# A change to a kernel

A Trainium2 kernel in raw Bass. Each change is traced through the code before it is run; then its result is given, and at the end why.

## The inputs

From the reference program:

~~~python
kernel_name = 'mk_early_fusion_embed_d1_tok_img256_r4_ad0d34'
~~~

The reference program's inputs, by name, type and shape:

~~~text
x: float32 [8, 64, 128, 128]
x_txt: int32 [8, 77]
itok_BS_0_4999: int32 [8, 77]
fside_BS_outcomes: float32 [8, 77]
fside_BS_delta_ts: float32 [8, 77]
L0_tok_W_q: float32 [64, 64]
L0_tok_W_k: float32 [64, 64]
L0_tok_W_v: float32 [64, 64]
L0_tok_W_o1: float32 [64, 16]
L0_tok_b_o1: float32 [16]
L0_tok_ln_g: float32 [16]
L0_tok_ln_b: float32 [16]
L0_tok_W_o2: float32 [16, 16]
L0_tok_b_o2: float32 [16]
L0_txt_h_qa: float32 [5000, 64]
L0_txt_h_v: float32 [2000, 64]
L0_txt_h_r: float32 [1250, 64]
L0_txt_E_type_w: float32 [3, 16]
L0_txt_W_o: float32 [1]
L0_txt_W_delta: float32 [1]
L0_txt_W_proj_w: float32 [64, 82]
L0_txt_W_proj_b: float32 [64]
L0_txt_ln_gamma: float32 [64]
L0_txt_ln_beta: float32 [64]
L0_attn_Wk: float32 [64, 64]
L0_attn_Wq: float32 [64, 64]
L0_attn_Wv: float32 [64, 64]
L0_attn_Wlr: float32 [64, 1]
L0_attn_blr: float32 [1]
L0_attn_Ws: float32 [2, 64, 64]
L0_attn_bs: float32 [2, 64]
L0_ffn_router_w1: float32 [64, 32]
L0_ffn_router_b1: float32 [32]
L0_ffn_router_w2: float32 [32, 6]
L0_ffn_router_b2: float32 [6]
L0_ffn_expert_w1: float32 [6, 64, 64]
L0_ffn_expert_b1: float32 [6, 64]
L0_ffn_expert_w2: float32 [6, 64, 64]
L0_ffn_expert_b2: float32 [6, 64]
L0_ffn_expert_w3: float32 [6, 64, 64]
L0_ffn_expert_b3: float32 [6, 64]
~~~

## The kernel

This version passes the check below. Parts that the changes do not touch are left out, as marked.

~~~python
from contextlib import ExitStack
import concourse.bass as bass
import numpy as np
from concourse import mybir
F32 = mybir.dt.float32
BF16 = mybir.dt.bfloat16
I32 = mybir.dt.int32
U32 = mybir.dt.uint32
ALU = mybir.AluOpType
ACT = mybir.ActivationFunctionType
AX = mybir.AxisListType.X
P = 128
IMAGES, C, H, W = 8, 64, 128, 128
GRID = H // 4
CHUNKS = 8
POINTS = 8
HEADS = 8
DH = C // HEADS
HID = C // 4
SLOTS = IMAGES + 1
GROUP = 3
COLS = CHUNKS * C
PAIRS = CHUNKS // 2
TXT_B, TXT_L = 8, 77
TXT_CHUNKS = 5
TXT_ROWS = 5000
TYPE_DIM = 16
CAT = C + TYPE_DIM + 3
EXPERTS = 6
RH = 32
EPAIRS = EXPERTS // 2
LR, WD, MAX_ALR = 0.001, 0.01, 0.1
LN_EPS = 1e-5
RING = 4
PRIME = 8
GELU_C, GELU_A = 0.7978845608028654, 0.044715
ROUND = 8388608.0
RSQRT_SEED = 1597463007.0
EARLY = [("ident", 128), ("wq2", 128), ("wo1", 2 * HID), ("wo2", 128), ("wk2", 128), ("wv2", 128),
         ("bo1", 128), ("lng", 128), ("lnb", 128), ("bo2", 128), ("refw", 32), ("refpx", 16)]
LATE = [("mk", 128), ("mv", 128), ("mlr", 128), ("mq", 128), ("mw1", 128), ("mw2", 128), ("mw2t", 128),
# ... lines 42 to 46 left out
def columns(entries):
    at, where = 0, {}
    for name, n in entries:
        where[name] = (at, n)
        at += n
    return where, at
def build(nc, x_pairs, x_ref, early, late, txt_idx, txt_table, type_table, out):
    with ExitStack() as ctx:
        def sb(name, shape, dt=F32):
            return ctx.enter_context(nc.sbuf_tensor(name, shape, dt))
        def bank(name):
            return ctx.enter_context(nc.psum_tensor(name, [P, 512], F32))
        sems = {}
        def sem(name):
            if name not in sems:
                sems[name] = ctx.enter_context(nc.semaphore(name))
            return sems[name]
        w_early = sb("w_early", [P, columns(EARLY)[1]])
        w_late = sb("w_late", [P, columns(LATE)[1]])
        def par(name, rows=P):
            tile, entries = (w_early, EARLY) if name in dict(EARLY) else (w_late, LATE)
            at, n = columns(entries)[0][name]
            return tile[0:rows, at:at + n]
# ... lines 70 to 86 left out
        wts = sb("wts", [P, CHUNKS, POINTS * 4])
        row_next = sb("row_next", [P, CHUNKS * POINTS])
        row_base = sb("row_base", [P, 1])
        row = sb("row", [P, CHUNKS * POINTS], I32)
        stat = sb("stat", [P, 8, CHUNKS])
        var = sb("var", [P, 2, CHUNKS])
        rstd = sb("rstd", [P, 2, CHUNKS])
        newton = sb("newton", [P, 2, CHUNKS])
        seed = sb("seed", [P, 2, CHUNKS], I32)
        gath = sb("gath", [P, RING, POINTS, 4 * C])
        gathw = sb("gathw", [P, 2, 4, POINTS * C])
        smpT = sb("smpT", [P, 2, 512])
        qk = sb("qk", [P, POINTS * C])
        score = sb("score", [P, 2, POINTS, HEADS])
        prob = sb("prob", [P, 2, POINTS, HEADS])
        av = sb("av", [P, POINTS * C])
        ha = sb("ha", [P, 4, HEADS])
        ho = sb("ho", [P, C])
        h_all = sb("h_all", [P, SLOTS, COLS])
        q_all = sb("q_all", [P, SLOTS, COLS])
        T = {n: sb("t_" + n, [P, COLS]) for n in
# ... lines 108 to 120 left out
        sel_b = sb("sel_b", [18, EPAIRS * P], BF16)
        ring = gath[:, :, :, :].rearrange("p r a b -> p r (a b)")
        e1 = ring[:, 0, 0:2 * COLS].rearrange("p (k n) -> p k n", k=2)
        e2 = ring[:, 0, 2 * COLS:4 * COLS].rearrange("p (k n) -> p k n", k=2)
        e2r = ring[:, 1, 0:2 * COLS].rearrange("p (k n) -> p k n", k=2)
        rhT = sb("rhT", [2 * RH, 2, COLS])
        NE = CHUNKS * EXPERTS
# ... lines 128 to 149 left out
        params_in, txt_in, late_in, ready = sem("params_in"), sem("txt_in"), sem("late_in"), sem("ready")
        ref_in, ref_used = sem("ref_in"), sem("ref_used")
        gathered = [sem(f"gathered{k}") for k in range(RING)]
        txt_gathered, rows_txt = sem("txt_gathered"), sem("rows_txt")
        rows_a, rows_b = sem("rows_a"), sem("rows_b")
        issued_a, issued_b = sem("issued_a"), sem("issued_b")
        weighed, summed, smp_copied, kv_made = sem("weighed"), sem("summed"), sem("smp_copied"), sem("kv_made")
        scored, exped, attended = sem("scored"), sem("exped"), sem("attended")
        keys_read = sem("keys_read")
        qry_moved = sem("qry_moved")
        s_dve, s_act = sem("s_dve"), sem("s_act")
        def made(name):
            return sem("made_" + name)
        def read(name):
            return sem("read_" + name)
        AUX = ["qf", "off1", "qry", "u", "og", "k0", "off2", "z1", "v", "z2", "lr", "q", "k1t", "dk", "dz2t", "dz1t"]
        AUX_Q = [n for n in AUX if n in ("qf", "qry", "off1", "og", "off2")]
        AUX_B = ["u", "z1", "k0", "z2", "v", "lr", "q", "k1t", "dk", "dz2t", "dz1t"]
        bank_of = {n: b_aux[k % 3] for k, n in enumerate(AUX)}
        def user_before(name, order):
            k = order.index(name)
            same = [n for n in order if bank_of[n] is bank_of[name]]
            earlier = [n for n in same if order.index(n) < k]
            return (earlier[-1], True) if earlier else (same[-1], False)
        UNITS = 2 * EPAIRS
        GUNITS = GROUP * UNITS
        GROUPS = SLOTS // GROUP
        e1_bank, e2_bank, r_bank, y_bank = b_k, b_v, b_smp, b_g
        PE_WITHIN = {5: [("rt", 0)], 6: [("rt", 1)], 7: [("rt", 2)], 12: [("rh", 1)], 13: [("rh", 2)],
                     14: [("lg", 1), ("lg", 2)]}
        PE_ROUNDS = {0: [("z1", 0), ("z1", 1)], 1: [("z1", 2)], 2: [("z2", 0)], 3: [("z2", 1)], 4: [("z2", 2)],
                     10: [("u2", 0), ("u2", 1)], 11: [("rh", 0), ("u2", 2)], 12: [("lg", 0)]}
        ACT_ROUNDS = {0: [("sg1", 0)], 1: [("sg1", 1)], 2: [("sg1", 2)], 3: [("sg2", 0)], 4: [("sg2", 1)],
# ... lines 183 to 185 left out
        OWN_ROUNDS = {0: [("r3", 0)], 1: [("r48", 0)], 3: [("r3", 1)], 5: [("r48", 1)], 7: [("r48", 2)], 9: [("r3", 2)]}
        DVE_ROUNDS = {0: [("s1", 0)], 1: [("s1", 1)], 2: [("s1", 2)], 3: [("s2", 0)], 4: [("s2", 1)],
# ... lines 188 to 192 left out
        CAUX = [x for m in range(GUNITS) for x in PE_WITHIN.get(m, []) + PE_ROUNDS.get(m, [])]
        RAUX = [x for m in sorted(OWN_ROUNDS) for x in OWN_ROUNDS[m]]
# ... lines 195 to 198 left out
        CNAMES = ["z1", "z2", "rt", "u2", "rh", "lg", "r3", "r48"]
# ... lines 200 to 206 left out
        SG = [T[n] for n in ("sg1", "sg2", "lr")]
        SI = [T[n] for n in ("s1", "s2", "d2")]
        K1 = [T[n] for n in ("k1", "dp", "dz2")]
        RES = [T[n] for n in ("res", "dz1", "k1t")]
        UN = [T[n] for n in ("u", "k0", "uT")]
        def h_of(slot):
            return h_all[:, bass.ds(slot, 1), :].rearrange("p a n -> p (a n)")
        def q_of(slot):
            return q_all[:, bass.ds(slot, 1), :].rearrange("p a n -> p (a n)")
        def groups_loop(eng, one_group):
            with eng.Fori(0, GROUPS - 1) as g:
                one_group(g, True)
            one_group(GROUPS - 1, False)
        def phase3_sync(sp):
            with sp.Fori(0, SLOTS) as s:
                sp.wait_ge(y_done, s + (PRIME + 1))
                sp.dma_start(out[bass.ds(s, 1)].rearrange("a p n -> (a p) n"), h_of(s)).then_inc(stored, 16)
            sp.wait_ge(stored, 16 * SLOTS)
        def phase23_tensor(pe, keep_busy):
            ident = par("ident")
# ... lines 227 to 234 left out
            def c1(name, k, base):
# ... lines 236 to 247 left out
                elif name == "rt":
                    pe.wait_ge(sem("c_res_done"), n)
                    for j in range(PAIRS):
                        last = pe.transpose(dst[:, j * 128:(j + 1) * 128], RES[k][:, j * 128:(j + 1) * 128], ident)
                elif name == "u2":
                    pe.wait_ge(sem("c_normed"), n)
                    for j in range(PAIRS):
                        last = pe.transpose(dst[:, j * 128:(j + 1) * 128], UN[k][:, j * 128:(j + 1) * 128], ident)
                elif name == "rh":
                    pe.wait_ge(cread("u2"), n)
                    pe.sem_inc(sem("rh_started"), 1)
                    last = pe.matmul(dst[0:2 * RH, :], par("rw1"), q_of(slot), start=True, stop=True)
                elif name == "lg":
                    pe.wait_ge(cread("rh"), n)
                    for j in range(PAIRS):
                        last = pe.matmul(dst[:, j * 12:(j + 1) * 12], rhT[:, k % 2, j * 128:(j + 1) * 128],
                                         par("rw2", 2 * RH), start=True, stop=True)
                elif name == "r3":
                    pe.wait_ge(sem("c_rout_done"), n)
                    pe.sem_inc(sem("r3_started"), 1)
                    for c in range(CHUNKS):
                        col = (c % 2) * COLS + (c // 2) * 128
                        last = pe.transpose(dst[:, :].bitcast(BF16)[0:18, col:col + 128],
                                            rout3[:, k * CHUNKS + c, :], ident_b[:, :])
                elif name == "r48":
                    pe.wait_ge(sem("c_rout_done"), n)
                    pe.sem_inc(sem("r48_started"), 1)
                    last = pe.transpose(dst[0:NE, 0:P], rout[:, k, :], ident)
                last.then_inc(cmade(name), 1)
            def one_group(g, more):
                units = g * GUNITS + PRIME
                def l1(m):
                    k, p, b = m // UNITS, m % UNITS // 2, m % 2
                    pe.wait_ge(e1_done, units + m)
                    pe.matmul(e1_bank[:, :], ew1_half[:, b, p * P:(p + 1) * P], q_of(g * GROUP + k),
                              start=True, stop=True).then_inc(l1_made, 1)
                def l2(m):
                    k, p, b = m // UNITS, m % UNITS // 2, m % 2
                    pe.wait_ge(e1_done, units + (m + 1))
                    pe.wait_ge(e2_done, units + (m - 1))
                    pe.matmul(e2_bank[m % 2][:, :], par("ew2")[:, p * P:(p + 1) * P], e1[:, m % 2, :],
                              start=True, stop=True).then_inc(l2_made, 1)
                    if m % UNITS == 0:
                        pe.wait_ge(cread("r3"), g * GROUP + (k + PRIME + 1))
                    pe.wait_ge(e2r_done, units + m)
                    pe.matmul(r_bank[:, :], sel_b[:, p * P:(p + 1) * P], rout3T[:, k, b * COLS:(b + 1) * COLS],
                              start=True, stop=True).then_inc(r_made, 1)
                def l3(m):
# ... lines 296 to 301 left out
                    pe.wait_ge(e2r_done, units + (m + 1))
                    for j in range(PAIRS):
                        at = (2 * j + b) * C
                        last = pe.matmul(y_bank[:, at:at + C], e2r[:, m % 2, j * 128:(j + 1) * 128],
# ... lines 306 to 329 left out
        def phase3_scalar(act, chain, link, copy, sigmoid):
# ... lines 331 to 388 left out
            groups_loop(act, one_group)
        def phase23_vector(dve, steps, step, sync, link, bc, chunked, rsqrt_of, add_bias_sums):
            link(dve.memset(ew1_half[:, :, :], 0.0))
            for b in range(2):
                half = slice(b * C, (b + 1) * C)
                step(dve.tensor_copy(ew1_half[half, b, :], par("ew1")[half, :]))
            step(dve.tensor_copy(ident_b[:, :], par("ident")))
# ... lines 396 to 401 left out
            sync()
            dve.sem_inc(sem("grad_masked"), 1)
            dve.wait_ge(made("gsum"), 1)
            link(dve.tensor_copy(grad2[:, :], b_aux[0][:, 0:258]))
# ... lines 406 to 416 left out
            for k in range(2):
                for b in range(2):
                    half = slice(b * C, (b + 1) * C)
                    step(dve.tensor_copy(nw[half, k, half], npar[half, k * C:(k + 1) * C]))
            sync()
# ... lines 422 to 424 left out
            def pick(which, probs, best):
                link(dve.tensor_reduce(best, v3(probs), AX, ALU.max))
                link(dve.tensor_tensor(v3(key[:, :, :]), v3(probs), bc(best, EXPERTS), ALU.is_equal))
                link(dve.tensor_tensor(key[:, :, :], key[:, :, :],
                                       par("first").unsqueeze(1).broadcast_to([P, GROUP, NE]), ALU.mult))
                link(dve.tensor_reduce(top[:, 7, :], v3(key[:, :, :]), AX, ALU.max))
                link(dve.tensor_tensor(v3(hot[:, which, :, :]), v3(key[:, :, :]), bc(top[:, 7, :], EXPERTS),
                                       ALU.is_equal))
            def c1(name, k, base):
# ... lines 434 to 447 left out
                if name == "h2":
                    dve.wait_ge(cmade("rt"), n)
                    dve.tensor_tensor(h_of(slot), h_of(slot), cbank[("rt", k)][:, :], ALU.add).then_inc(cread("rt"), 1)
                    dve.wait_ge(cread("rt"), n)
                    dve.sem_inc(sem("mean_started"), 1)
                    link(dve.tensor_reduce(neg_mean[:, k, :], chunked(h_of(slot)), AX, ALU.add))
                    link(dve.tensor_scalar(neg_mean[:, k, :], neg_mean[:, k, :], -1.0 / C, None, ALU.mult))
                    dve.tensor_tensor(chunked(UN[k][:, :]), chunked(h_of(slot)), bc(neg_mean[:, k, :], C), ALU.add
                                      ).then_inc(sem("c_mean_done"), 1)
                if name == "var":
# ... lines 458 to 465 left out
                if name == "normal":
                    dve.tensor_tensor(chunked(UN[k][:, :]), chunked(UN[k][:, :]), bc(crstd[:, k, :], C), ALU.mult
                                      ).then_inc(sem("c_normed"), 1)
                if name == "lg":
# ... lines 470 to 472 left out
                if name == "shift":
                    dve.wait_ge(cread("lg"), base + (PRIME + GROUP))
                    link(dve.tensor_reduce(top[:, 0, :], v3(lg[:, :, :]), AX, ALU.max))
                    dve.tensor_tensor(v3(lg[:, :, :]), v3(lg[:, :, :]), bc(top[:, 0, :], EXPERTS), ALU.subtract
                                      ).then_inc(sem("c_lgx_done"), GROUP)
                if name == "best":
                    dve.wait_ge(sem("c_exp_done"), n)
                    link(dve.tensor_reduce(top[:, 0, :], v3(pe_[:, :, :]), AX, ALU.add))
                    link(dve.reciprocal(top[:, 1, :], top[:, 0, :]))
                    link(dve.tensor_tensor(v3(prb[:, :, :]), v3(pe_[:, :, :]), bc(top[:, 1, :], EXPERTS), ALU.mult))
                    pick(0, prb[:, :, :], top[:, 2, :])
                if name == "second":
# ... lines 485 to 489 left out
                if name == "weights":
# ... lines 491 to 493 left out
                    link(dve.tensor_tensor(top[:, 5, :], top[:, 5, :], top[:, 6, :], ALU.mult))
                    step(dve.tensor_tensor(v3(hot[:, 0, :, :]), v3(hot[:, 0, :, :]), bc(top[:, 6, :], EXPERTS), ALU.mult))
                    link(dve.tensor_tensor(v3(hot[:, 1, :, :]), v3(hot[:, 1, :, :]), bc(top[:, 5, :], EXPERTS), ALU.mult))
                    link(dve.tensor_tensor(rout[:, :, :], hot[:, 0, :, :], hot[:, 1, :, :], ALU.add))
                    part = lambda i: rout3[:, :, i * EXPERTS:(i + 1) * EXPERTS]
                    link(dve.tensor_copy(part(0), v3(rout[:, :, :])))
                    link(dve.tensor_tensor(v3(rest[:, :, :]), v3(rout[:, :, :]), part(0), ALU.subtract))
                    link(dve.tensor_copy(part(1), v3(rest[:, :, :])))
                    dve.tensor_tensor(part(2), v3(rest[:, :, :]), part(1), ALU.subtract
                                      ).then_inc(sem("c_rout_done"), GROUP)
            def one_group(g, more):
                dve.sem_clear(s_dve)
                steps[0] = 0
                units = g * GUNITS + PRIME
                for m in range(GUNITS + 2):
                    if 1 <= m <= GUNITS:
                        u = m - 1
                        dve.wait_ge(e2_done, units + (u + 1))
                        dve.wait_ge(r_made, units + (u + 1))
                        dve.wait_ge(l3_made, units + (u - 1))
                        dve.tensor_tensor(e2r[:, u % 2, :], e2[:, u % 2, :], r_bank[:, :], ALU.mult
                                          ).then_inc(e2r_done, 1)
                    if m >= 2 and (m - 1) % UNITS == 0:
                        k = (m - 2) // UNITS
                        dve.wait_ge(l3_made, units + (m - 1))
                        dve.tensor_tensor(h_of(g * GROUP + k), h_of(g * GROUP + k), y_bank[:, :], ALU.add
                                          ).then_inc(y_done, 1)
                    if more:
                        for name, k in DVE_ROUNDS.get(m, []):
                            c1(name, k, g * GROUP + GROUP)
                sync()
            for m in range(GUNITS + 2):
                for name, k in DVE_ROUNDS.get(m, []):
                    c1(name, k, 0)
            groups_loop(dve, one_group)
        block = ctx.enter_context(nc.Block())
        @block.sync
        def _(sp):
            sp.dma_start(w_early[:, :], early).then_inc(params_in, 16)
            sp.dma_start(xref[:, :, :, :].rearrange("p k n c -> p (k n c)"), x_ref[0]).then_inc(ref_in, 16)
            sp.dma_start(txt_i[:, :], txt_idx).then_inc(txt_in, 16)
            sp.dma_start(w_late[:, :], late).then_inc(late_in, 16)
            for s in ([ref_used, rows_a, rows_b, issued_a, issued_b, weighed, summed, smp_copied, kv_made,
                       qry_moved] + [made(n) for n in AUX] + [read(n) for n in AUX]
                      + [sem(n) for n in ("hidden_done", "gelu_square", "gelu_arg", "gelu_tanh", "gelu_done", "mean_done", "var_done", "rstd_done",
                                          "normed", "sg1_done", "sg2_done", "dz2_done", "dz1_done")]):
                sp.sem_inc(s, PRIME)
            for s in (keys_read, scored, exped, sem("grads_added"), sem("bias_summed")):
                sp.sem_inc(s, PRIME - 1)
            sp.sem_inc(attended, PRIME - 2)
            for s in PHASE3_SEMS:
                sp.sem_inc(s, PRIME)
            with sp.Fori(0, IMAGES) as i:
                sp.wait_ge(ref_used, i + (PRIME + 1))
                sp.dma_start(xref[:, :, :, :].rearrange("p k n c -> p (k n c)"),
                             x_ref[bass.ds(i + 1, 1)].rearrange("a p n -> (a p) n")).then_inc(ref_in, 16)
            phase3_sync(sp)
        @block.gpsimd
        def _(pool):
            def gather(dst, table, index, done, index_used=None):
                pool.indirect_dma_start(dst, None, table, bass.IndirectOffsetOnAxis(ap=index.bitcast(U32), axis=0),
                                        engine_sem=index_used).then_inc(done, 16)
            pool.wait_ge(txt_in, 16)
            pool.wait_ge(rows_txt, 1)
            for j in range(TXT_CHUNKS):
                gather(txt_cat[:, j, 0:C], txt_table, txt_row[:, j:j + 1], txt_gathered)
                gather(txt_cat[:, j, C:C + TYPE_DIM], type_table, txt_i[:, j:j + 1], txt_gathered)
            with pool.Fori(0, IMAGES) as i:
                for c in range(CHUNKS):
                    if c == 0:
                        pool.wait_ge(rows_a, i + (PRIME + 1))
                    if c == CHUNKS // 2:
                        pool.wait_ge(rows_b, i + (PRIME + 1))
                    pool.wait_ge(weighed, i * CHUNKS + (PRIME + c - RING + 1))
                    pool.sem_inc(sem("slots_taken"), 1)
                    for n in range(POINTS):
                        k = c * POINTS + n
                        used = {(3, 7): issued_a, (7, 7): issued_b}.get((c, n))
                        gather(gath[:, c % RING, n, :], x_pairs, row[:, k:k + 1], gathered[c % RING], used)
        @block.tensor
        def _(pe):
            ident = par("ident")
            def transpose4(dst, src, width=128):
                for j in range(PAIRS):
                    last = pe.transpose(dst[:, j * 128:(j + 1) * 128], src[:, j * width:j * width + 128], ident)
                return last
            def bank_free(name, order, now, before):
                user, same_turn = user_before(name, order)
                if same_turn:
                    pe.wait_ge(read(user), now(user))
                elif before is not None:
                    pe.wait_ge(read(user), before(user))
            def points_stage(name, order, now, before):
                def mm(dst, lhsT, rhs, **kw):
                    return pe.matmul(dst, lhsT, rhs, start=True, stop=True, **kw)
                bank_free(name, order, now, before)
                dst = bank_of[name]
                if name == "qf":
                    pe.wait_ge(ref_used, now("ref"))
                    for j in range(PAIRS):
                        for k in range(4):
                            last = pe.matmul(dst[:, j * 128:(j + 1) * 128],
                                             xrefw[:, k, 2 * j:2 * j + 2, :].rearrange("p a c -> p (a c)"),
                                             ident, is_transpose=True, start=(k == 0), stop=(k == 3))
                elif name == "qry":
                    for j in range(PAIRS):
                        last = mm(dst[:, j * 128:(j + 1) * 128], qfT[:, j * 128:(j + 1) * 128], par("wq2"))
                elif name == "off1":
                    pe.wait_ge(read("qf"), now("qf"))
                    pe.wait_ge(sem("weights_ready"), 1)
                    for j in range(PAIRS):
                        last = mm(dst[:, j * 32:(j + 1) * 32], qfT[:, j * 128:(j + 1) * 128], par("wo1"))
                elif name == "og":
# ... lines 607 to 612 left out
            def mlp_stage(name, order, now, before):
                def mm(w, src):
                    return pe.matmul(dst[:, :], w, src[:, :], start=True, stop=True)
# ... lines 616 to 637 left out
                elif name == "k1t":
                    for j in range(PAIRS):
                        cols = slice(j * 128, (j + 1) * 128)
                        for part, first in (("k0", True), ("s1", False)):
                            last = pe.matmul(dst[:, cols], T[part][:, cols], ident, is_transpose=True,
# ... lines 643 to 652 left out
            def gradients(n):
                kw = dict(start=False, stop=False, skip_group_check=True)
                pe.wait_ge(read("dz2t"), n)
                for j in range(PAIRS):
                    cols = slice(j * 128, (j + 1) * 128)
                    pe.matmul(b_g[:, 0:128], T["k1t"][:, cols], T["dz2t"][:, cols], **kw)
                pe.wait_ge(read("dz1t"), n)
                for j in range(PAIRS):
                    cols = slice(j * 128, (j + 1) * 128)
                    last = pe.matmul(b_g[:, 128:256], T["u"][:, cols], T["dz1t"][:, cols], **kw)
                last.then_inc(sem("grads_added"), 1)
            def keep_busy(n):
                for _ in range(n):
                    pe.matmul(b_smp[:, 0:256], ident, par("gmask"), start=True, stop=True)
            pe.wait_ge(params_in, 16)
            first = lambda name: PRIME + 1
            for name in AUX_Q:
                points_stage(name, AUX_Q, first, None)
            pe.wait_ge(late_in, 16)
            pe.wait_ge(sem("txt_cat_done"), 1)
            pe.wait_ge(txt_gathered, 32 * TXT_CHUNKS)
            pe.wait_ge(read("og"), PRIME + 1)
            pe.wait_ge(read("off2"), PRIME + 1)
            pe.wait_ge(read("qry"), PRIME + 1)
            pe.transpose(b_aux[2][:, 0:128], par("mk"), ident).then_inc(made("mkt"), 1)
            pe.wait_ge(read("mkt"), 1)
            pe.matmul(b_aux[2][:, 128:256], T["sg1"][:, 0:128], par("mw1"), start=True, stop=True
                      ).then_inc(made("mkw1"), 1)
            for j in range(TXT_CHUNKS):
                last = pe.transpose(b_aux[j // 4][0:CAT, (j % 4) * 128:(j % 4) * 128 + 128], txt_cat[:, j, :], ident)
            last.then_inc(made("txt_t"), 1)
            pe.wait_ge(read("txt_t"), 1)
            for j in range(TXT_CHUNKS):
                last = pe.matmul(b_aux[0][:, j * C:(j + 1) * C], T["s1" if j == 4 else "k1"][0:CAT, (j % 4) * 128:(j % 4) * 128 + 128],
                                 par("txtw", CAT), start=True, stop=True)
            last.then_inc(made("txt_p"), 1)
            pe.wait_ge(read("txt_p"), 1)
            pe.wait_ge(read("mkw1"), 1)
            pe.matmul(b_g[:, 0:256], T["dz1t"][:, 0:128], T["dz2t"][:, 0:256], start=True, stop=False,
                      skip_group_check=True)
            with pe.Fori(0, IMAGES) as i:
                def now(name):
                    ahead = name in AUX_Q or name in ("ref", "g")
                    return i + (PRIME + (2 if ahead else 1))
                def before(name):
                    return i + PRIME
                def sum_corners(c):
                    pe.wait_ge(weighed, i * CHUNKS + (PRIME + c + 1))
                    pe.wait_ge(smp_copied, i * CHUNKS + (PRIME + c))
                    for j in range(PAIRS):
                        for k in range(4):
                            last = pe.matmul(b_smp[:, j * 128:(j + 1) * 128],
                                             gathw[:, c % 2, k, j * 128:(j + 1) * 128], ident,
                                             is_transpose=True, start=(k == 0), stop=(k == 3))
                    last.then_inc(summed, 1)
                def keys_values(c):
                    pe.wait_ge(smp_copied, i * CHUNKS + (PRIME + c + 1))
                    pe.wait_ge(keys_read, i * CHUNKS + (PRIME + c))
                    pe.wait_ge(attended, i * CHUNKS + (PRIME + c - 1))
                    for j in range(PAIRS):
                        cols = slice(j * 128, (j + 1) * 128)
                        pe.matmul(b_k[:, cols], smpT[:, c % 2, cols], par("wk2"), start=True, stop=True)
                        last = pe.matmul(b_v[c % 2][:, cols], smpT[:, c % 2, cols], par("wv2"), start=True, stop=True)
                    last.then_inc(kv_made, 1)
                FIRST = {7: ["dk"]}
                EARLIER = {1: ["qf"], 3: ["u"], 4: ["off2", "z1"], 7: ["dz2t"]}
                LATER = {1: ["off1", "qry"], 3: ["og", "k0"], 4: ["v"], 5: ["z2", "lr", "q"], 6: ["k1t"],
                         7: ["dz1t"]}
                for r in range(CHUNKS):
                    for name in FIRST.get(r, []):
                        mlp_stage(name, AUX, now, before)
                    sum_corners(r)
                    if r == 0:
                        gradients(i + PRIME)
                    for name in EARLIER.get(r, []):
                        (points_stage if name in AUX_Q else mlp_stage)(name, AUX, now, before)
                    keys_values(r)
                    for name in LATER.get(r, []):
                        (points_stage if name in AUX_Q else mlp_stage)(name, AUX, now, before)
            gradients(PRIME + IMAGES)
            last_now = lambda name: PRIME + IMAGES + 1
            pe.wait_ge(smp_copied, PRIME + IMAGES * CHUNKS)
            for name in AUX_B:
                keep_busy({"u": 19, "z1": 2, "z2": 3, "dk": 4, "dz1t": 2}.get(name, 0))
                mlp_stage(name, AUX_B, last_now, lambda name: PRIME + IMAGES)
            gradients(PRIME + IMAGES + 1)
            phase23_tensor(pe, keep_busy)
        @block.scalar
        def _(act):
            chain = [0]
            def link(ins):
                chain[0] += 1
                ins.then_inc(s_act, 1)
                act.wait_ge(s_act, chain[0])
            def copy(dst, src):
                return act.activation(dst, src, ACT.Identity)
            def sigmoid(sg, src, half_bias):
                link(act.activation(sg, src, ACT.Tanh, bias=half_bias, scale=0.5))
                return act.activation(sg, sg, ACT.Copy, bias=0.5, scale=0.5)
            def moved(dst, name, now):
                act.wait_ge(made(name), now(name))
                copy(dst, bank_of[name][:, 0:dst.shape[1]]).then_inc(read(name), 1)
            def squares(slot_ap, now):
                act.wait_ge(sem("mean_done"), now("m"))
                act.sem_inc(sem("squares_started"), 1)
                for c in range(CHUNKS):
                    ins = act.activation(T["sq"][:, c * C:(c + 1) * C], slot_ap[:, c * C:(c + 1) * C], ACT.Square,
                                         bias=stat[:, 1, c:c + 1], accum_out=var[:, 0, c:c + 1])
                ins.then_inc(sem("var_done"), 1)
            def means(slot_ap, n):
                act.wait_ge(attended, n)
                act.sem_inc(sem("means_started"), 1)
                for c in range(CHUNKS):
                    ins = act.activation(T["sq"][:, c * C:(c + 1) * C], slot_ap[:, c * C:(c + 1) * C], ACT.Copy,
                                         scale=-1.0 / C, accum_out=stat[:, 1, c:c + 1])
                ins.then_inc(sem("mean_done"), 1)
            def normalise(dst, src, n):
                act.wait_ge(sem("rstd_done"), n)
                act.sem_inc(sem("normalise_started"), 1)
                for c in range(CHUNKS):
                    ins = act.activation(dst[:, c * C:(c + 1) * C], src[:, c * C:(c + 1) * C], ACT.Identity,
                                         bias=stat[:, 3, c:c + 1], scale=rstd[:, 0, c:c + 1])
                ins.then_inc(sem("normed"), 1)
# ... lines 776 to 833 left out
            with act.Fori(0, IMAGES) as i:
                act.sem_clear(s_act)
                chain[0] = 0
                def now(name):
                    if name == "attended":
                        return i * CHUNKS + PRIME
                    return i + (PRIME + (2 if name in AUX_Q or name == "a" else 0 if name == "grads_before" else 1))
                EARLIER = {2: ["squares"], 3: ["square", "normalise", "gelu"], 4: ["k0"], 6: ["sg2", "lr", "q"], 7: ["k1t"]}
                LATER = {0: ["bias_sums"], 1: ["qf", "means", "qry"], 3: ["u", "og"], 4: ["sg1"], 7: ["dz2t", "dz1t"]}
                def parts(names):
                    for part in names:
                        if part in ("qf", "qry", "square", "gelu", "og"):
                            points_part(part, now)
                        else:
                            mlp_part(part, now, h_all[:, bass.ds(i, 1), :].rearrange("p a n -> p (a n)"),
                                     q_all[:, bass.ds(i, 1), :].rearrange("p a n -> p (a n)"))
                for r in range(CHUNKS):
                    parts(EARLIER.get(r, []))
                    act.wait_ge(summed, i * CHUNKS + (PRIME + r + 1))
                    act.wait_ge(kv_made, i * CHUNKS + (PRIME + r - 1))
                    copy(smpT[:, r % 2, :], b_smp[:, :]).then_inc(smp_copied, 1)
                    c = (r - 1) % CHUNKS
                    act.wait_ge(scored, i * CHUNKS + (PRIME + r))
# ... lines 857 to 877 left out
        def _(dve):
            steps = [0]
            def step(ins):
                steps[0] += 1
                ins.then_inc(s_dve, 1)
                return steps[0]
            def sync():
                dve.wait_ge(s_dve, steps[0])
            def link(ins):
                step(ins)
                sync()
            def bc(ap, n):
                return ap.unsqueeze(len(ap.shape)).broadcast_to(list(ap.shape) + [n])
            def chunked(ap):
                return ap.rearrange("p (n c) -> p n c", n=CHUNKS)
            def rsqrt_of(*tiles, first=True, newtons=3):
                v, y, t, s = (x[:, :, :].rearrange("p a n -> p (a n)") for x in tiles)
                if first:
                    link(dve.tensor_scalar(s, v.bitcast(I32), 1, None, ALU.logical_shift_right))
                    link(dve.tensor_scalar(y.bitcast(I32), s, -1.0, RSQRT_SEED, ALU.mult, ALU.add))
                for _ in range(newtons):
                    link(dve.scalar_tensor_tensor(t, y, -0.5, v, ALU.mult, ALU.mult))
                    link(dve.tensor_tensor(t, t, y, ALU.mult))
                    link(dve.scalar_tensor_tensor(y, t, 1.5, y, ALU.add, ALU.mult))
            def rsqrt():
                rsqrt_of(var, rstd, newton, seed)
            def rsqrt_tokens(n):
                dve.wait_ge(sem("var_done"), n)
                link(dve.tensor_scalar(var[:, 0, :], var[:, 0, :], 1.0 / C, LN_EPS, ALU.mult, ALU.add))
                rsqrt()
                dve.tensor_tensor(stat[:, 3, :], stat[:, 1, :], rstd[:, 0, :], ALU.mult).then_inc(sem("rstd_done"), 1)
            def weigh_reference(now):
                dve.tensor_tensor(xrefw[:, :, :, :].rearrange("p k n c -> p (k n) c"),
                                  xref[:, :, :, :].rearrange("p k n c -> p (k n) c"),
                                  bc(par("refw"), C), ALU.mult).then_inc(ref_used, 1)
            def points_round(r, now, tokens):
                if r == 2:
# ... lines 915 to 924 left out
                    else:
                        rsqrt()
                    link(dve.tensor_tensor(hv, hv, bc(rstd[:, 1, :], HID), ALU.mult))
                    link(dve.tensor_tensor(oh[:, :], oh[:, :], par("lng"), ALU.mult))
                    dve.tensor_tensor(oh[:, :], oh[:, :], par("lnb"), ALU.add).then_inc(sem("hidden_done"), 1)
# ... lines 930 to 937 left out
                if r == 4:
# ... lines 939 to 952 left out
                    for dx in range(2):
                        step(dve.tensor_tensor(wts_next[:, :, dx, :].rearrange("p n b -> p b n"),
                                               frac[:, dx:dx + 1, :, 0].broadcast_to([P, 2, CHUNKS * POINTS]),
                                               frac[:, :, :, 1], ALU.mult))
                    step(dve.scalar_tensor_tensor(row_next[:, :], corner[:, :, 1], float(W), corner[:, :, 0],
                                                  ALU.mult, ALU.add))
            def rows_live(half, now):
                cols = slice(half * 32, half * 32 + 32)
                dve.tensor_scalar(row[:, cols], row_next[:, cols], row_base[:, 0:1], None, ALU.add
                                  ).then_inc((rows_a, rows_b)[half], 1)
            def add_bias_sums(n):
                dve.wait_ge(sem("bias_summed"), n)
                step(dve.tensor_tensor(grad[:, 256:258], grad[:, 256:258], bias_sums[:, :], ALU.add))
# ... lines 966 to 999 left out
            def scores_and_attention(r, base, dst):
                c, a = (r - 1) % CHUNKS, (r - 2) % CHUNKS
                sc, pr = score[:, c % 2, :, :], prob[:, a % 2, :, :]
                if r <= CHUNKS:
                    dve.wait_ge(kv_made, base + r)
                    dve.tensor_tensor(qk[:, :].rearrange("p (n c) -> p n c", n=POINTS),
                                      b_k[:, :].rearrange("p (n c) -> p n c", n=POINTS),
                                      qry[:, c * C:(c + 1) * C].unsqueeze(1).broadcast_to([P, POINTS, C]), ALU.mult
                                      ).then_inc(keys_read, 1)
                dve.wait_ge(exped, base + (r - 1))
                total = step(dve.tensor_reduce(ha[:, 1, :], pr.rearrange("p n h -> p h n"), AX, ALU.add))
                weighed_values = step(dve.tensor_tensor(
                    av[:, :].rearrange("p (m d) -> p m d", d=DH),
                    b_v[a % 2][:, :].rearrange("p (m d) -> p m d", d=DH),
                    bc(pr.rearrange("p n h -> p (n h)"), DH), ALU.mult))
                if r <= CHUNKS:
                    dve.wait_ge(keys_read, base + r)
# ... lines 1017 to 1020 left out
                dve.wait_ge(s_dve, weighed_values)
                summed_values = step(dve.tensor_reduce(ho[:, :], av[:, :].rearrange("p (n c) -> p c n", n=POINTS),
                                                       AX, ALU.add))
                if r <= CHUNKS:
# ... lines 1025 to 1027 left out
                dve.tensor_tensor(dst[:, a * C:(a + 1) * C].rearrange("p (h d) -> p h d", d=DH),
                                  ho[:, :].rearrange("p (h d) -> p h d", d=DH),
                                  bc(ha[:, 2, :], DH), ALU.mult).then_inc(attended, 1)
                if r <= CHUNKS:
                    dve.wait_ge(s_dve, largest)
                    dve.tensor_tensor(sc, sc, ha[:, 0:1, :].broadcast_to([P, POINTS, HEADS]), ALU.subtract
                                      ).then_inc(scored, 1)
            first = lambda name: PRIME + 1
# ... lines 1036 to 1050 left out
            for name, n in (("wo1", 2), ("bo1", CHUNKS)):
                w = par(name).rearrange("p (n k) -> p n k", n=n)
                link(dve.tensor_reduce(stat[:, 0, 0:n], w, AX, ALU.add))
                link(dve.tensor_scalar(stat[:, 0, 0:n], stat[:, 0, 0:n], -1.0 / HID, None, ALU.mult))
                link(dve.tensor_tensor(w, w, bc(stat[:, 0, 0:n], HID), ALU.add))
            dve.sem_inc(sem("weights_ready"), 1)
            sync()
            dve.wait_ge(ref_in, 16)
# ... lines 1059 to 1061 left out
            for n in range(CHUNKS):
                step(dve.scalar_tensor_tensor(refb[:, n, :, :], bo2[:, n, :, :], 4.0,
                                              refpx[:, n:n + 1, :].broadcast_to([P, POINTS, 2]), ALU.mult, ALU.add))
            for r in (2, "gelu_arg", 3, 4):
                points_round(r, first, None)
            sync()
            rows_live(0, None)
            rows_live(1, None)
            dve.wait_ge(rows_b, PRIME + 1)
            link(dve.tensor_scalar(row_base[:, :], row_base[:, :], float(H * W), None, ALU.add))
            step(dve.tensor_copy(wts[:, :, :].rearrange("p n k -> p (n k)"),
                                 wts_next[:, :, :, :].rearrange("p n a b -> p (n a b)")))
            dve.wait_ge(late_in, 16)
            step(dve.tensor_tensor(mvk[:, :], par("mv"), par("mk"), ALU.subtract))
            step(dve.tensor_scalar(txt_cat[:, :, C + TYPE_DIM], par("outc"), par("txts")[:, 0:1], None, ALU.mult))
            step(dve.tensor_scalar(txt_cat[:, :, C + TYPE_DIM + 1], par("dt"), par("txts")[:, 1:2], None, ALU.mult))
            sync()
            dve.memset(txt_cat[:, :, CAT - 1:CAT], 1.0).then_inc(sem("txt_cat_done"), 1)
            nt = TXT_CHUNKS
            tx = T["res"][:, 0:nt * C].rearrange("p (n c) -> p n c", n=nt)
            ty = T["sq"][:, 0:nt * C].rearrange("p (n c) -> p n c", n=nt)
            proj = b_aux[0][:, 0:nt * C].rearrange("p (n c) -> p n c", n=nt)
            dve.wait_ge(made("txt_p"), 1)
            link(dve.tensor_reduce(stat[:, 0, 0:nt], proj, AX, ALU.add))
            link(dve.tensor_scalar(stat[:, 1, 0:nt], stat[:, 0, 0:nt], -1.0 / C, None, ALU.mult))
            dve.tensor_tensor(tx, proj, bc(stat[:, 1, 0:nt], C), ALU.add).then_inc(read("txt_p"), 1)
            dve.wait_ge(read("txt_p"), 1)
            link(dve.tensor_tensor(ty, tx, tx, ALU.mult))
            link(dve.tensor_reduce(var[:, 0, 0:nt], ty, AX, ALU.add))
            link(dve.tensor_scalar(var[:, 0, :], var[:, 0, :], 1.0 / C, LN_EPS, ALU.mult, ALU.add))
            rsqrt()
            link(dve.tensor_tensor(tx, tx, bc(rstd[:, 0, 0:nt], C), ALU.mult))
            link(dve.tensor_tensor(tx, tx, par("txtg").unsqueeze(1).broadcast_to([P, nt, C]), ALU.mult))
            link(dve.tensor_tensor(h_all[:, 0, 0:nt * C].rearrange("p (n c) -> p n c", n=nt), tx,
                                   par("txtb").unsqueeze(1).broadcast_to([P, nt, C]), ALU.add))
            with dve.Fori(0, IMAGES) as i:
                dve.sem_clear(s_dve)
                steps[0] = 0
                ahead = AUX_Q + ["t", "a", "g", "ref"]
                now = lambda name: i + (PRIME + (2 if name in ahead else 1))
                slot = lambda k: h_all[:, bass.ds(k, 1), :].rearrange("p a n -> p (a n)")
                def weigh(c):
                    if c < RING:
                        dve.wait_ge(gathered[c], i * (2 * 16 * POINTS) + 16 * POINTS)
                    else:
                        dve.wait_ge(gathered[c % RING], i * (2 * 16 * POINTS) + 2 * 16 * POINTS)
                    dve.wait_ge(summed, i * CHUNKS + (PRIME + c - 1))
                    dve.tensor_tensor(gathw[:, c % 2, :, :].rearrange("p k (n c) -> p n k c", n=POINTS),
                                      gath[:, c % RING, :, :].rearrange("p n (k c) -> p n k c", k=4),
                                      bc(wts[:, c, :].rearrange("p (n k) -> p n k", k=4), C), ALU.mult
                                      ).then_inc(weighed, 1)
                for r in range(CHUNKS):
                    weigh(r)
                    if r == 3:
                        points_round("gelu_arg", now, None)
                    if r == 1:
                        dve.wait_ge(qry_moved, i + (PRIME + 1))
                    scores_and_attention(r, i * CHUNKS + PRIME, slot(i) if r < 2 else slot(i + 1))
                    if r == 1:
                        add_bias_sums(i + PRIME)
                    if r == 0:
                        dve.wait_ge(ref_in, i * 16 + 32)
                        dve.wait_ge(made("qf"), i + (PRIME + 1))
                        weigh_reference(now)
                    if r < 7:
                        mlp_round(r, now, slot(i))
                    points_round(r, now, i + (PRIME + 1))
                    if r == 4:
                        dve.wait_ge(issued_a, i + (PRIME + 1))
                        sync()
                        rows_live(0, now)
                    if r == 7:
                        step(dve.tensor_copy(wts[:, :, :].rearrange("p n k -> p (n k)"),
                                             wts_next[:, :, :, :].rearrange("p n a b -> p (n a b)")))
                        dve.wait_ge(issued_b, i + (PRIME + 1))
                        rows_live(1, now)
                        dve.wait_ge(rows_b, i + (PRIME + 2))
                        step(dve.tensor_scalar(row_base[:, :], row_base[:, :], float(H * W), None, ALU.add))
                        mlp_round(r, now, slot(i))
                sync()
            dve.sem_clear(s_dve)
            steps[0] = 0
            for r in range(CHUNKS, CHUNKS + 2):
                scores_and_attention(r, (IMAGES - 1) * CHUNKS + PRIME, h_all[:, IMAGES, :])
            dve.wait_ge(attended, IMAGES * CHUNKS + PRIME)
            last_now = lambda name: PRIME + IMAGES + 1
            add_bias_sums(PRIME + IMAGES)
            link(dve.tensor_reduce(stat[:, 0, :], chunked(h_all[:, IMAGES, :]), AX, ALU.add))
            link(dve.tensor_scalar(stat[:, 1, :], stat[:, 0, :], -1.0 / C, None, ALU.mult))
            dve.wait_ge(sem("grads_added"), PRIME + IMAGES)
            dve.tensor_tensor(chunked(T["u"][:, :]), chunked(h_all[:, IMAGES, :]), bc(stat[:, 1, :], C), ALU.add
                              ).then_inc(sem("mean_done"), 1)
            dve.wait_ge(sem("var_done"), PRIME + IMAGES + 1)
            link(dve.tensor_reduce(var[:, 0, :], chunked(T["sq"][:, :]), AX, ALU.add))
            link(dve.tensor_scalar(var[:, 0, :], var[:, 0, :], 1.0 / C, LN_EPS, ALU.mult, ALU.add))
            rsqrt()
            dve.tensor_tensor(chunked(T["u"][:, :]), chunked(T["u"][:, :]), bc(rstd[:, 0, :], C), ALU.mult
                              ).then_inc(sem("normed"), 1)
            for r in range(5, 8):
                mlp_round(r, last_now, h_all[:, IMAGES, :])
            phase23_vector(dve, steps, step, sync, link, bc, chunked, rsqrt_of, add_bias_sums)
def blocks(ms):
    out = np.zeros((sum(m.shape[0] for m in ms), sum(m.shape[1] for m in ms)), np.float32)
    r = c = 0
    for m in ms:
        out[r:r + m.shape[0], c:c + m.shape[1]] = m
        r, c = r + m.shape[0], c + m.shape[1]
    return out
def kernel(**inputs):
# ... lines 1171 to 1177 left out
    def rows(v, n=P):
        return np.broadcast_to(v.reshape(1, -1), (n, v.size))
    def pack(entries, parts):
        where, total = columns(entries)
        out = np.zeros((P, total), np.float32)
        for name, m in parts.items():
            at, n = where[name]
            assert m.shape[1] == n, (name, m.shape, n)
            out[:m.shape[0], at:at + n] = m
        return out
# ... lines 1188 to 1200 left out
    early = pack(EARLY, {
        "ident": eye, "wq2": blocks([tok["W_q"].T] * 2), "wo1": blocks([tok["W_o1"]] * 2),
        "wo2": blocks([tok["W_o2"]] * CHUNKS), "wk2": blocks([tok["W_k"].T] * 2), "wv2": blocks([tok["W_v"].T] * 2),
        "bo1": rows(np.tile(tok["b_o1"], CHUNKS)), "lng": rows(np.tile(tok["ln_g"], CHUNKS)),
        "lnb": rows(np.tile(tok["ln_b"], CHUNKS)), "bo2": rows(np.tile(tok["b_o2"], CHUNKS)),
        "refw": refw.reshape(P, 32), "refpx": np.stack([rx, ry], axis=2).reshape(P, 16)})
    def per_token(v):
        flat = v.reshape(-1)
        return np.concatenate([flat, np.zeros(P * TXT_CHUNKS - flat.size, flat.dtype)]).reshape(P, TXT_CHUNKS)
    chunk = np.arange(CHUNKS)[None]
    live = (chunk < TXT_CHUNKS) & (np.arange(P)[:, None] * TXT_CHUNKS + chunk < TXT_B * TXT_L)
    live = live.reshape(P, PAIRS, 2).transpose(2, 1, 0).reshape(2, 1, COLS)
    lossw = np.broadcast_to(live, (2, C, COLS)).reshape(P, COLS) * np.float32(MAX_ALR / C)
    half = np.kron(np.eye(2), np.ones((C, C)))
# ... lines 1215 to 1221 left out
    late = pack(LATE, {
# ... lines 1223 to 1225 left out
        "mkrep": np.tile(mem["Wk"], (1, 2)),
        "par": np.tile(np.concatenate([mem["Ws"][0], mem["Ws"][1], col(mem["bs"][0]), col(mem["bs"][1])], axis=1), (2, 1)),
        "blr": rows(mem["blr"]), "stack": np.tile(np.eye(C, dtype=np.float32), (2, 2)),
        "gmask": np.tile(half.astype(np.float32), (1, 2)), "lossw": lossw,
        "rw1": blocks([ffn["router_w1"]] * 2), "rb1": col(np.tile(ffn["router_b1"], 2)),
        "rw2": blocks([ffn["router_w2"]] * 2), "rb2": rows(np.tile(ffn["router_b2"], CHUNKS)),
        "first": rows(np.tile(np.arange(EXPERTS, 0, -1).astype(np.float32), CHUNKS)),
        "ew1": np.tile(np.concatenate([w1[e] for e in range(EXPERTS)], axis=1), (2, 1)),
# ... lines 1234 to 1249 left out
    args = [nc.dram_tensor(k, v.shape, mybir.dt.from_np(v.dtype), kind="ExternalInput").ap() for k, v in arrays.items()]
    args.append(nc.dram_tensor("tokens_out", (SLOTS, P, COLS), F32, kind="ExternalOutput").ap())
# ... lines 1252 to 1257 left out
~~~

## The check

Each version is built for the chip and then run in the instruction-level simulator with its race detector on. The run must end, and the outputs must be finite and agree with the reference within bounds. A version can fail by a data race, a semaphore race, a deadlock, NaN or inf, wrong values, a read of memory that it has not written, or a refusal by the build. The simulator fills memory that was never written with NaN and refuses most reads of bytes that still belong to an earlier tile. The race detector takes semaphore waits and drains, with what follows from them, as order. Queue order serves between TensorE's matmuls and transposes, except in the row-tile case below; on another engine it does not order a compute instruction's write after an earlier compute instruction's read, whatever the distance. It also counts as data races, when nothing orders them, two engines on one PSUM bank and 32-partition quadrant, reads included; two matmuls from different row tiles of one tiling mode into one bank and quadrant; and two Pool instructions in which different Q7 cores both read or both write the same 16 partitions, the cores being counted from each operand's start partition. A wait on an engine's compute instruction covers its earlier compute instructions. Most reads of SBUF or PSUM bytes last written under another tensor's name are refused, padding included.

## Change 1, to the kernel above

~~~diff
--- before.py
+++ after.py
@@ -533,7 +533,8 @@
             sp.dma_start(xref[:, :, :, :].rearrange("p k n c -> p (k n c)"), x_ref[0]).then_inc(ref_in, 16)
             sp.dma_start(txt_i[:, :], txt_idx).then_inc(txt_in, 16)
             sp.dma_start(w_late[:, :], late).then_inc(late_in, 16)
-            for s in ([ref_used, rows_a, rows_b, issued_a, issued_b, weighed, summed, smp_copied, kv_made,
+            sp.sem_inc(weighed, 2 * PRIME)
+            for s in ([ref_used, rows_a, rows_b, issued_a, issued_b, summed, smp_copied, kv_made,
                        qry_moved] + [made(n) for n in AUX] + [read(n) for n in AUX]
                       + [sem(n) for n in ("hidden_done", "gelu_square", "gelu_arg", "gelu_tanh", "gelu_done", "mean_done", "var_done", "rstd_done",
                                           "normed", "sg1_done", "sg2_done", "dz2_done", "dz1_done")]):
@@ -564,7 +565,7 @@
                         pool.wait_ge(rows_a, i + (PRIME + 1))
                     if c == CHUNKS // 2:
                         pool.wait_ge(rows_b, i + (PRIME + 1))
-                    pool.wait_ge(weighed, i * CHUNKS + (PRIME + c - RING + 1))
+                    pool.wait_ge(weighed, i * (PAIRS * CHUNKS) + (2 * PRIME + PAIRS * (c - RING + 1)))
                     pool.sem_inc(sem("slots_taken"), 1)
                     for n in range(POINTS):
                         k = c * POINTS + n
@@ -697,9 +698,9 @@
                 def before(name):
                     return i + PRIME
                 def sum_corners(c):
-                    pe.wait_ge(weighed, i * CHUNKS + (PRIME + c + 1))
                     pe.wait_ge(smp_copied, i * CHUNKS + (PRIME + c))
                     for j in range(PAIRS):
+                        pe.wait_ge(weighed, i * (PAIRS * CHUNKS) + (2 * PRIME + PAIRS * c + j + 1))
                         for k in range(4):
                             last = pe.matmul(b_smp[:, j * 128:(j + 1) * 128],
                                              gathw[:, c % 2, k, j * 128:(j + 1) * 128], ident,
@@ -1106,10 +1107,12 @@
                     else:
                         dve.wait_ge(gathered[c % RING], i * (2 * 16 * POINTS) + 2 * 16 * POINTS)
                     dve.wait_ge(summed, i * CHUNKS + (PRIME + c - 1))
-                    dve.tensor_tensor(gathw[:, c % 2, :, :].rearrange("p k (n c) -> p n k c", n=POINTS),
-                                      gath[:, c % RING, :, :].rearrange("p n (k c) -> p n k c", k=4),
-                                      bc(wts[:, c, :].rearrange("p (n k) -> p n k", k=4), C), ALU.mult
-                                      ).then_inc(weighed, 1)
+                    for j in range(PAIRS):
+                        two = slice(2 * j, 2 * j + 2)
+                        dve.tensor_tensor(gathw[:, c % 2, :, j * 128:(j + 1) * 128].rearrange("p k (n c) -> p n k c", n=2),
+                                          gath[:, c % RING, two, :].rearrange("p n (k c) -> p n k c", k=4),
+                                          bc(wts[:, c, j * 8:j * 8 + 8].rearrange("p (n k) -> p n k", k=4), C), ALU.mult
+                                          ).then_inc(weighed, 1)
                 for r in range(CHUNKS):
                     weigh(r)
                     if r == 3:
~~~

### Trace

1. The diff, in order.
 - Sync priming: `weighed` leaves the PRIME list and gets its own `sp.sem_inc(weighed, 2 * PRIME)`, which is 16.
 - Pool: the wait on `weighed` before a chunk's gathers becomes `i * 32 + 16 + 4 * (c - 3)`. It guards the ring `gath` (4 slots).
 - TensorE `sum_corners`: the one wait on `weighed` ahead of the loops goes. A wait per j, `i * 32 + 16 + 4c + j + 1`, comes in. It touches `gathw` and `b_smp`.
 - VectorE `weigh`: one multiply becomes four, over points 2j and 2j+1, each adding 1 to `weighed`. It touches `gathw`, `gath` and `wts`.

2. Priming. The question is whether a wait on `weighed` can be met by both the sync increment and VectorE increments with no order between them. The Pool waits at i = 0 are 4, 8, 12 and 16 for c = 0 to 3, then 20, 24, 28 and 32. The value 4 can only come from the single increment of 16, because VectorE first increments `weighed` in `weigh(0)`, behind `dve.wait_ge(gathered[0], 128)`. That count comes from gathers which Pool issues after its own wait for 4. So the order is prime, Pool wait, gathers, `gathered[0]`, first VectorE increment. The waits for 8, 12 and 16 are met by the prime already seen. The value 20 needs the prime and all four pieces of chunk 0. No wait is ambiguous, and the new place in the sync queue changes nothing, since one atomic add still precedes every use.

3. Pool reuse of a ring slot. Chunk c overwrites slot c % 4, last read by `weigh(c - 4)`. The fourth piece of chunk c - 4 brings the count to `i * 32 + 16 + 4 * (c - 4) + 4`, which equals the new wait.
 - i = 0, c = 4: 20, the end of chunk 0.
 - i = 3, c = 0: 96 + 16 - 12 = 100. Chunk 4 of trip 2 ends at 64 + 16 + 20 = 100.
 - i = 7, c = 7: 224 + 16 + 16 = 256. Chunk 3 of that trip ends at 224 + 16 + 16 = 256.
 Each is exact, so no gather lands under a piece still reading.

4. Can that exact wait stall? Pool at c = 4 needs `weigh(0)` finished, whose own waits are only for `gathered[0]` and for `summed` at 7, primed to 8. At c = 7 it needs chunk 3, whose gathers were issued earlier. The chunk distances equal those of the old counts, so no new cycle appears.

5. Shapes of a piece. `gathw[:, c % 2, :, j*128:(j+1)*128]` is [128, 4, 128], rearranged with n = 2 to [128, 2, 4, 64]. `gath[:, c % RING, two, :]` is [128, 2, 256], which becomes [128, 2, 4, 64]. `wts[:, c, j*8:j*8+8]` has 8 values, viewed as [2, 4] and broadcast to [2, 4, 64]. For j = 3 the points are 6 and 7, columns 384 to 511, weights 24 to 31. Together the four pieces cover 512 columns for each of four corners, with no overlap. Point n sits at column 64n, as before. All operands are fp32 in SBUF, start at partition 0 and have the same number of dims as the old instruction, so the engine accepts them and no quadrant mismatch arises.

6. TensorE reads. Transpose (j, k) reads `gathw[:, c % 2, k, j*128:(j+1)*128]`, exactly the columns of piece j. The question is whether the wait covers piece j. Piece j of chunk c leaves the count at `i * 32 + 16 + 4c + j + 1`: at i = 0, c = 0 it is 17, 18, 19, 20; at i = 4, c = 5 it is 165 to 168; at i = 7, c = 7 it is 269 to 272. The waits carry the same numbers. VectorE is a strict FIFO by the Trainium skill's TensorE page, and the check says that a wait on an engine's compute instruction covers its earlier compute instructions. The read is ordered.

7. `gathw` reuse. All four pieces of chunk c write half c % 2 after `dve.wait_ge(summed, i * CHUNKS + (PRIME + c - 1))`. `summed` reaches that value when `sum_corners(c - 2)` ends, with its last transpose. For c = 2, i = 0 that is 9, chunk 0. For c = 0, i = 1 it is 15, chunk 6 of trip 0. That transpose follows all reads of the half on the one TensorE queue, so the write after read closes. The earlier write by `weigh(c - 2)` is ordered through the same chain.

8. The bank `b_smp`. TensorE may now write piece 0's columns before VectorE finishes pieces 1 to 3. Who else touches the bank then? ScalarE's `copy(smpT..., b_smp)` waits for `summed`, set only by the last transpose, and `smp_copied` is still awaited before the first one. VectorE's multiplies touch only SBUF. The accumulation groups stay sequential: each j opens with `start=(k == 0)` and finishes its four before the next j. The wait falls between groups. The PSUM page of the Trainium skill says a `first_mm` clears bits, not data, so finished columns survive.

9. Orders lost with the removed wait. After `sum_corners`, TensorE has awaited the fourth piece, hence every VectorE instruction before it; later stages keep at least the old order. Only the first three groups start sooner, and they use `gathw`, `ident` and `b_smp`, covered above.

10. `wts`. At r = 7 VectorE rewrites `wts` after four reads in `weigh(7)`, and queue order alone does not serve there. In between, `scores_and_attention` runs `dve.wait_ge(s_dve, weighed_values)`, where that step is later than all four pieces, so it covers them. The closing `sync()` of each trip orders the new `wts` before `weigh(0)`. `gathered` is awaited once, ahead of the four pieces, and covers the whole slot.

11. Left out: `points_round`, `mlp_round`, `mlp_stage`, `points_part`, `mlp_part` and part of the ScalarE loop. No printed line outside the diff waits on `weighed`. The final count 272 is far below the 2048 that each `gathered` semaphore reaches. No buffer grows.

12. Weighing. The arithmetic per element is unchanged, every count was rescaled by four, and no fault was found. The riskiest new access is the TensorE read of piece j before the chunk is complete; `pe.wait_ge(weighed, ... + PAIRS * c + j + 1)` closes it. Next comes the Pool overwrite of a ring slot, closed by the exact wait of step 3. The forecast is a pass.

Verdict before the run: it passes the check (chance of passing: 94 in 100).

### Result

The version passed the check. It also gave the right result on a Trainium2 chip.

## Why change 1 passed

A near version failed with a semaphore race:

~~~text
SemaphoreRace: DVE (I-2799) increments semaphore 116:weighed from 19 to 20 and is not ordered after Pool (I-296)'s wait for it >= 12, which can be met by SP (I-111) (incremented it to 16) and also by this update: on hardware the wait may pass after either.
~~~

From that version to this one:

~~~diff
--- before.py
+++ after.py
@@ -534,10 +534,10 @@
             sp.dma_start(txt_i[:, :], txt_idx).then_inc(txt_in, 16)
             sp.dma_start(w_late[:, :], late).then_inc(late_in, 16)
-            for s in ([ref_used, rows_a, rows_b, issued_a, issued_b, weighed, summed, smp_copied, kv_made,
+            sp.sem_inc(weighed, 2 * PRIME)
+            for s in ([ref_used, rows_a, rows_b, issued_a, issued_b, summed, smp_copied, kv_made,
                        qry_moved] + [made(n) for n in AUX] + [read(n) for n in AUX]
                       + [sem(n) for n in ("hidden_done", "gelu_square", "gelu_arg", "gelu_tanh", "gelu_done", "mean_done", "var_done", "rstd_done",
                                           "normed", "sg1_done", "sg2_done", "dz2_done", "dz1_done")]):
                 sp.sem_inc(s, PRIME)
-            sp.sem_inc(weighed, PRIME)
             for s in (keys_read, scored, exped, sem("grads_added"), sem("bias_summed")):
                 sp.sem_inc(s, PRIME - 1)
~~~

The place most open to failure is the rescaled priming of `weighed`. Pool's first trip waits `i * (PAIRS * CHUNKS) + (2 * PRIME + PAIRS * (c - RING + 1))`, which is 4, 8, 12 and 16 for c = 0 to 3. None of these needs a VectorE piece.

The line that keeps it right is `sp.sem_inc(weighed, 2 * PRIME)`, one step from 0 to 16. VectorE's first increment comes after `dve.wait_ge(gathered[0], ...)`. Those gathers are issued after Pool's wait for 4, and only the prime can meet that wait. So the full 16 has landed before any piece counts, and only the prime can meet 8, 12 and 16.

The near version primed in two steps of `PRIME`. The first 8 already met the waits for 4 and 8 and let chunk 0's gathers go. Four pieces could then raise 8 to 12 and meet Pool's wait for 12; the second increment, from 8 to 16, could meet it too. The message names this: Pool's wait for 12 "can be met by SP (I-111) (incremented it to 16) and also by" the DVE update from 19 to 20, the fourth piece. The deciding rule, from the message, is that different unordered increments must not be able to meet one wait.

The data stays ordered because the wait for piece j in `sum_corners` equals the count that piece leaves. Pool's wait likewise equals the count at the end of chunk c - 4.

The trace in hindsight. The forecast was right. Step 2 decided it: it asked whether the prime and VectorE's increments could both meet one Pool wait, then closed that through the wait for 4, the gathers and `gathered[0]`, relying on a single increment of 16. The near version shows that this singleness is what matters. Recounted: Pool waits 4, 8, 12, 16, then 20 to 32; 100 at i = 3, c = 0; 165 to 168 at i = 4, c = 5; final count 272. One statement in step 12 is false: not every count was rescaled by four. The parts that count chunks were multiplied by four, while the priming value and the matching base in the waits only doubled, from 8 to 16. The waits and the priming use the same base, so the forecast is not affected. The simulator and chip results agree with the shapes in step 5 and with the absence of a stall argued in step 4. Step 11 lists left-out code, and nothing was guessed from it.

To carry over. When an instruction is split and its semaphore counts are rescaled, check that the whole new priming value lands before the first counted increment can run, or that the increment is ordered after each wait which the priming is meant to meet; priming in two parts can let work through on the first part and leave a later wait open to either source.
